# A change to a kernel

A Trainium2 kernel in raw Bass. Each change is traced through the code before it is run; then its result is given, and at the end why.

## The inputs

From the reference program:

~~~python
kernel_name = 'mk_prb_d1_jaxref_r4_80b870'
_drawn_inputs = setup_inputs
def setup_inputs(seed: int=0):
    np.random.seed(seed)
    _w = jnp.asarray
    def _L0_attn_setup():
        import jax, jax.numpy as jnp
        import numpy as np
        HEADS = 32
        key = jax.random.key(seed)
        ks = jax.random.split(key, 5)
        H = 1024
        B, S = (2, 512)
        w_scale = 1.0 / np.sqrt(H)
        return {'x': jax.random.normal(ks[0], (B, S, H), dtype=jnp.float32), 'attn_qkvw': jax.random.normal(ks[1], (H, 3 * H), dtype=jnp.float32) * w_scale, 'attn_qkvb': jax.random.normal(ks[2], (3 * H,), dtype=jnp.float32) * 0.02, 'attn_ow': jax.random.normal(ks[3], (H, H), dtype=jnp.float32) * w_scale, 'attn_ob': jax.random.normal(ks[4], (H,), dtype=jnp.float32) * 0.02}
    _L0_attn_in = _L0_attn_setup()
    def _L0_ffn_setup():
        import jax, jax.numpy as jnp
        import numpy as np
        IN_F = 1024
        OUT_F = 1024
        RANK = 8
        NUM_EXPERTS = 64
        TOP_K = 16
        ROUTER_DIM = 16
        ALPHA = 32
        SCALING = ALPHA / TOP_K
        BOTTLENECK = NUM_EXPERTS * RANK
        key = jax.random.key(seed)
        ks = jax.random.split(key, 5)
        x = jax.random.normal(ks[0], (4, 1024, IN_F), dtype=jnp.float32)
        bound_a = float(np.sqrt(6.0 / IN_F))
        A_w = jax.random.uniform(ks[1], (BOTTLENECK, IN_F), jnp.float32, -bound_a, bound_a)
        B_w = jax.random.normal(ks[2], (OUT_F, BOTTLENECK), dtype=jnp.float32) * 0.02
        Wq_w = jax.random.normal(ks[3], (ROUTER_DIM, IN_F), dtype=jnp.float32) * 0.02
        keys = jax.random.normal(ks[4], (NUM_EXPERTS, ROUTER_DIM), dtype=jnp.float32) * 0.01
        return {'x': x, 'A_w': A_w, 'B_w': B_w, 'Wq_w': Wq_w, 'keys': keys}
    _L0_ffn_in = _L0_ffn_setup()
    _d = {'L0_attn_x': _L0_attn_in['x'], 'L0_attn_attn_qkvw': _L0_attn_in['attn_qkvw'], 'L0_attn_attn_qkvb': _L0_attn_in['attn_qkvb'], 'L0_attn_attn_ow': _L0_attn_in['attn_ow'], 'L0_attn_attn_ob': _L0_attn_in['attn_ob'], 'L0_ffn_A_w': _L0_ffn_in['A_w'], 'L0_ffn_B_w': _L0_ffn_in['B_w'], 'L0_ffn_Wq_w': _L0_ffn_in['Wq_w'], 'L0_ffn_keys': _L0_ffn_in['keys']}
    _x0 = _d['L0_attn_x']
    _d['L0_attn_x'] = jax.random.normal(jax.random.fold_in(jax.random.key(seed), 1), (1, 2048, 1024), dtype=_x0.dtype)
    del _x0
    return _d
def setup_inputs(seed=0):
    import zlib
    import numpy as np
    out = dict(_drawn_inputs(seed))
    spreads = {}
    factors = {'L0_attn_attn_qkvb': 2.833, 'L0_attn_attn_ob': 2.885}
    for name, (base, spread) in spreads.items():
        noise = np.random.default_rng([zlib.crc32(name.encode()), seed]).standard_normal(out[name].shape)
        drawn = base * np.exp(spread * noise) if base else spread * noise
        out[name] = jnp.asarray(drawn.astype(out[name].dtype))
    for name, factor in factors.items():
        out[name] = (out[name] * factor).astype(out[name].dtype)
    return out
~~~

## The kernel

This version passes the check below. Parts that the changes do not touch are left out, as marked.

~~~python
from contextlib import ExitStack
import concourse.bass as bass
from concourse import mybir
F32 = mybir.dt.float32
F32R = mybir.dt.float32r
ALU = mybir.AluOpType
ACT = mybir.ActivationFunctionType
AX_X = mybir.AxisListType.X
P = 128
T = 2048
D = 1024
HEADS = 32
HD = D // HEADS
SCALE = HD ** -0.5
EPS = 1e-5
KT = D // P
TT = T // P
NQ = 512
QB = T // NQ
CHUNK = NQ // P
EXPERTS = 64
RANK = 8
BOTTLENECK = EXPERTS * RANK
ROUTER = 16
# ... lines 25 to 31 left out
WROW = KT * P + 1
WSLOT = (KT * P // HD + 1) * HD
V_TILES = 8
V_GROUPS = (D // NQ) * (TT // V_TILES)
V_STEPS = V_GROUPS * KT
V_SLOTS = 4
PACK = 3 * HD
# ... lines 39 to 43 left out
LAST_POOL_TILES = [1, 2, 4, 5, 7, 8, 10]
LAST_POOL_ORDER = [2, 3, 4, 5, 6, 7, 8, 9, 10]
LAST_ONES_TILES = [11, 12, 13, 14, 15]
LAST = HEADS - 1
SLOTS = 3
RING = 8
LEAD = 4
TRANSPOSED_AT = TT - LEAD + 1
WIDE_FROM = (HEADS - 2, TT - LEAD)
# ... lines 53 to 62 stand in the diff
    eng.wait_ge(sem, value)
def project_inputs(nc, x, wcat, wv, vb, keys_t, qk_scr, v_scr, gate_scr, cz_scr, ehi, elo, stage, qk0, q12, k12, v01,
                   part_max0, z3_stored):
    with ExitStack() as ctx:
        def sb(name, shape, dt=F32):
            return ctx.enter_context(nc.sbuf_tensor(name, shape, dt))
        def sem(name):
            return ctx.enter_context(nc.semaphore(name))
        xhi = sb("xhi", [P, KT, T], F32R)
        xlo = sb("xlo", [P, KT, T], F32R)
        wraw = sb("wraw", [P, 2, WSLOT])
        whi = sb("whi", [P, 2, KT * P], F32R)
        wlo = sb("wlo", [P, 2, KT * P], F32R)
        ident = sb("ident", [P, P])
        keys = sb("keys", [2 * ROUTER, EXPERTS])
        vbias = v01[:, :, :, :].rearrange("p u t c -> p (u t c)")
        stats = sb("stats", [P, CHUNK, 2, 6])
        mv = sb("mv", [P, CHUNK, 2])
        std = sb("std", [P, CHUNK, 2])
# ... lines 82 to 85 left out
        ps = ctx.enter_context(nc.psum_tensor("ps_a", [P, 8, NQ], F32))
# ... lines 87 to 111 left out
        whi_done = sem("whi_done")
        wlo_done = sem("wlo_done")
        mm_ready = sem("mm_ready")
# ... lines 115 to 176 left out
        def _(sp):
            def load_w(blk, slot):
                sp.dma_start(wraw[:, slot, 0:WROW], wcat[bass.ds(blk, 1), :, :].rearrange("a p n -> (a p) n")) \
                    .then_inc(w_loaded[slot], 16)
# ... lines 181 to 184 left out
            def store_qk(blk, u):
                row = (blk - 1) * P
                for part, ev in ((0, ehi), (1, elo)):
                    sp.dma_start(qk_scr[part, bass.ds(row, P), :], ev[:, u, :]).then_inc(stored[u], 16)
# ... lines 189 to 198 left out
            sp.wait_ge(wlo_done, 1)
# ... lines 200 to 280 left out
        def _(pool):
# ... lines 282 to 308 left out
        def _(pe):
            pe.wait_ge(ident_done, 2)
            def transpose_x(n):
# ... lines 312 to 314 left out
                for k in range(KT):
                    last = pe.transpose(ps[:, 4 + 2 * (t % 2) + k // 4, (k % 4) * P:(k % 4 + 1) * P],
                                        xn[:, t, k * P:(k + 1) * P], ident[:, :])
                last.then_inc(xt_ready, 1)
            def router(c):
# ... lines 320 to 322 left out
                for k in range(KT):
                    for xx in (xhi, xlo):
                        last = pe.matmul(ps[0:2 * ROUTER, router_bank(c), :], w_router[:, k, :], xx[:, k, tk],
                                         start=(k == 0 and xx is xhi), stop=(k == KT - 1 and xx is xlo))
                last.then_inc(mm_ready, 1)
            def first_block(c, ks):
# ... lines 329 to 332 left out
                for k in ks:
                    wk = slice(k * P, (k + 1) * P)
                    for i, (w, xx) in enumerate(((whi, xhi), (whi, xlo), (wlo, xhi))):
                        last = pe.matmul(ps[:, c, :], w[:, 1, wk], xx[:, k, tk],
# ... lines 337 to 339 left out
            def project(slot, nb):
                n = 0
                tk = bass.ds(nb * NQ, NQ)
                for k in range(KT):
                    wk = slice(k * P, (k + 1) * P)
                    for w, xx in ((whi, xhi), (whi, xlo), (wlo, xhi)):
                        last = pe.matmul(ps_flat[:, tk], w[:, slot, wk], xx[:, k, tk],
# ... lines 347 to 366 left out
            for t in range(TT):
                last = pe.matmul(ps[:, 6 + t // 8, (t % 8) * EXPERTS:(t % 8 + 1) * EXPERTS],
# ... lines 369 to 372 left out
            for t in range(TT):
                last = pe.transpose(ps[0:EXPERTS, 4 + t // 4, (t % 4) * P:(t % 4 + 1) * P], sc[:, t, :], ident[:, :])
# ... lines 375 to 379 left out
            for n in range(V_STEPS):
                g, k = divmod(n, KT)
                pe.wait_ge(vlo_done, n + 1)
                for j in range(V_TILES):
# ... lines 384 to 388 left out
                    for i, (xx, w) in enumerate(((xhi, whi), (xlo, whi), (xhi, wlo))):
                        last = pe.matmul(ps[:, j, :], xx[:, k, t * P:(t + 1) * P], v_slot(w, n),
# ... lines 391 to 403 left out
            for z in range(Z_BLOCKS):
                blk = Z0 + z
                pe.wait_ge(wlo_done, blk + 1)
                for nb in range(QB):
# ... lines 408 to 413 left out
                    for k in range(KT):
                        wk, tk = slice(k * P, (k + 1) * P), slice(nb * NQ, (nb + 1) * NQ)
                        for w, xx in ((whi, xhi), (whi, xlo), (wlo, xhi)):
                            last = pe.matmul(ps[:, nb, :], w[:, (z + 1) % 2, wk], xx[:, k, tk],
# ... lines 418 to 427 left out
        def _(act):
# ... lines 429 to 436 left out
            def normalise(n):
                t = n % CHUNK
                act.wait_ge(shift_ready, n + 1)
                wait(act, xt_ready, n - CHUNK + 1)
                act.activation(xn[:, t, :], x_in[:, t, :], ACT.Identity, bias=mv[:, t, 0:1], scale=std[:, t, 1:2])                     .then_inc(xn_ready, 1)
# ... lines 442 to 457 left out
            def q_part(u, blk, nb):
                c = slice(nb * NQ, (nb + 1) * NQ)
                act.wait_ge(mm_ready, product(blk, nb))
                act.activation(ehi[:, u, c].bitcast(F32R), ps[:, nb, :], ACT.Identity,
                               bias=wraw[:, (u + 1) % 2, KT * P:WROW]).then_inc(hi_done, 1)
            def round_v(n):
                act.wait_ge(vw_loaded[n % V_SLOTS], 16 * (n // V_SLOTS + 1))
                if n < V_SLOTS:
                    act.wait_ge(mm_ready, product(Z0 - 2 + n // 2, 3))
                else:
                    act.wait_ge(v_ready, v_step(n - V_SLOTS))
                act.activation(v_slot(whi, n), v_slot(wraw, n), ACT.Copy).then_inc(vhi_done, 1)
# ... lines 470 to 500 left out
        def _(dve):
# ... lines 502 to 506 left out
            def variance(n):
# ... lines 508 to 510 left out
                wait(dve, xn_ready, n - CHUNK + 1)
# ... lines 512 to 514 left out
            def shift(n):
                t = n % CHUNK
                dve.wait_ge(std_ready, n + 1)
                dve.reciprocal(std[:, t, 1:2], std[:, t, 0:1]).then_inc(rstd_done, 1)
                dve.wait_ge(rstd_done, n + 1)
                dve.tensor_scalar(mv[:, t, 0:1], mv[:, t, 0:1], std[:, t, 1:2], -1.0, ALU.mult, ALU.mult)                     .then_inc(shift_ready, 1)
            def rest_x(n):
                dve.wait_ge(xhi_done, n + 1)
                tok = slice(n * P, (n + 1) * P)
                dve.tensor_tensor(xlo[:, :, tok], transposed(n % CHUNK), xhi[:, :, tok].bitcast(F32), ALU.subtract)                     .then_inc(xlo_done, 1)
            def router_query(c):
                dve.wait_ge(mm_ready, product(0, c))
                dve.tensor_copy(qr_t[:, c * NQ:(c + 1) * NQ], ps[0:2 * ROUTER, router_bank(c), :]).then_inc(lo_done, 1)
# ... lines 528 to 541 left out
            def rest(u, blk):
                for nb in range(QB):
                    c = slice(nb * NQ, (nb + 1) * NQ)
                    dve.wait_ge(hi_done, hi_count(blk, nb))
                    dve.scalar_tensor_tensor(out=elo[:, u, c].bitcast(F32R), in0=ps[:, nb, :],
                                             scalar=wraw[:, (u + 1) % 2, KT * P:WROW], in1=ehi[:, u, c],
                                             op0=ALU.add, op1=ALU.subtract).then_inc(lo_done, 1)
# ... lines 549 to 587 left out
            dve.tensor_copy(gate_t, ps[0:EXPERTS, 4:8, :].rearrange("p b n -> p (b n)")).then_inc(gate_t_ready, 1)
# ... lines 589 to 593 left out
            for n in range(V_GROUPS * V_TILES):
# ... lines 595 to 598 left out
                dve.tensor_tensor(v_out[:, j, :], ps[:, j, :], vbias[:, half * NQ:(half + 1) * NQ], ALU.add) \
                    .then_inc(v_taken, 1)
            for b in range(Z_BLOCKS):
# ... lines 602 to 604 left out
                for nb in range(QB):
                    for t, n in maxima0(QB * b + nb):
                        dve.wait_ge(max0_ready, QB * t + n + 1)
                        dve.tensor_reduce(part_max0[:, t, n:n + 1], ps[:, bank0(t, n), :], AX_X, ALU.max) \
                            .then_inc(max0_free, 1)
                    if (QB * TT - 1) in (QB * t + n for t, n in maxima0(QB * b + nb)):
                        dve.wait_ge(max0_free, QB * TT)
                        dve.tensor_reduce(row_max0[:, :], part_max0[:, :, :], AX_X, ALU.max).then_inc(rowmax0_ready, 1)
                    if (b, nb) == FLIP0_AT:
                        dve.wait_ge(flip0_ready, 1)
                        dve.tensor_scalar(neg_max0[:, :].bitcast(F32R), ps[0:TT, 4, 0:P], -1.0, None, ALU.mult) \
                            .then_inc(neg0_ready, 1)
                    c = slice(nb * NQ, (nb + 1) * NQ)
# ... lines 618 to 624 stand in the diff
        def sem(name):
# ... lines 626 to 644 stand in the diff
        ones_done = sem("ones_done")
        kq_loaded = [sem(f"kq_loaded{s}") for s in range(SLOTS)]
        v_loaded = [sem(f"v_loaded{s}") for s in range(SLOTS)]
# ... lines 648 to 650 left out
        pv_done = sem("pv_done")
        pool_done = sem("pool_done")
        cleared = sem("cleared")
        chained = [sem("chained0"), sem("chained1")]
        mx_ready = sem("mx_ready")
        mx_free = sem("mx_free")
# ... lines 657 to 670 stand in the diff
            return 16 * 6 * (h // SLOTS + (1 if h % SLOTS == 2 else 0))
        def v_count(h):
            return 16 * (h // SLOTS + (1 if h % SLOTS == 2 else 0))
        def maxima_at(h, t):
            if h == 0:
                first, count = (6 * (t - 1), 6) if t < 6 else (30 + 5 * (t - 6), 5)
                return [(1 + n // 64, n // QB % TT, n % QB) for n in range(first, first + count)] if t else []
            hn, tn = (h + 1, t + LEAD) if t + LEAD < TT else (h + 2, t + LEAD - TT)
            return [(hn, tn, b) for b in range(QB)] if hn < HEADS else []
        ring_order = []
        for h in range(HEADS):
            for t in range(TT):
                ring_order += [("max", *u) for u in maxima_at(h, t)]
                if t == SUMS_AT and h >= 1:
                    ring_order.append(("sum", h - 1, 0, 0))
                if t == TRANSPOSED_AT and h < LAST:
                    ring_order.append(("flip", h + 1, 0, 0))
        ring_order.append(("sum", LAST, 0, 0))
        ring_place = {u: n for n, u in enumerate(ring_order)}
# ... lines 690 to 693 left out
        def ring_bank(u):
            if u == ("sum", LAST, 0, 0):
                u = ("sum", LAST - 1, 0, 0)
            return RING_BANK + ring_place[u] % RING_BANKS
# ... lines 698 to 711 left out
        def wait_ring(eng, u):
            if u == ("sum", LAST, 0, 0):
                eng.wait_ge(sums_taken, LAST)
# ... lines 715 to 721 left out
            elif kind == "sum":
                eng.wait_ge(sums_taken, h + 1)
# ... lines 724 to 739 left out
        def tile(h, t):
            return psum_q[h % 2] if based(h, t) else probs[slot(h, t)]
# ... lines 742 to 750 left out
        def _(sp):
# ... lines 752 to 769 left out
            def invert_sums(h):
                sp.wait_ge(sums_taken, h + 1)
                for b in range(QB):
                    sp.dma_start(sums_q[b * HD:(b + 1) * HD, :], sums_b[b * HD:b * HD + 1, :]) \
                        .then_inc(sums_spread, 16)
                sp.wait_ge(recip_done, h + 1)
                sp.dma_start(recip_scr.rearrange("(p c) -> p c", p=P), recip_q[:, :]).then_inc(recip_stored, 16)
                sp.wait_ge(recip_stored, 16 * (h + 1))
                for b in range(QB):
                    sp.dma_start(recip_b[b * HD:(b + 1) * HD, :],
                                 recip_scr[b * NQ:(b + 1) * NQ].partition_broadcast(HD)).then_inc(recip_loaded, 16)
            def store_ctx(h):
                for b in range(QB):
                    sp.wait_ge(ctx_ready, h + 1)
                    sp.dma_start(cz_scr[BOTTLENECK + h * HD:BOTTLENECK + (h + 1) * HD, b * NQ:(b + 1) * NQ],
                                 out_ctx[h % 2][b * HD:(b + 1) * HD, :]).then_inc(ctx_stored[h % 2], 16)
            def load_ready_rows():
                for s in range(2):
                    sp.wait_ge(ctx_stored[s], 16 * QB * (4 * (READY_KT - Z_BLOCKS) // 2))
                for u in range(2):
                    sp.dma_start(craw[:, u, 0:READY_KT, :],
                                 cz_scr[0:READY_KT * P, u * P:(u + 1) * P].rearrange("(k p) t -> p k t", p=P)) \
                        .then_inc(ready_loaded[u], 16)
            load_keys(2)
            sp.wait_ge(z3_stored, 16 * QB)
            load_queries(2)
            load_values(2)
            sp.dma_start(w_early[:, :, :], w2[0:EARLY * P, :].rearrange("(k p) n -> p k n", p=P)) \
                .then_inc(early_loaded, 16)
            for h in range(HEADS):
                if h >= 1:
                    sp.wait_ge(pv_done, TT * h)
                    if h + 2 < HEADS:
                        load_keys(h + 2)
                    if h >= 2:
                        store_ctx(h - 2)
                    if h == LAST:
                        load_ready_rows()
                    if h + 2 < HEADS:
                        sp.wait_ge(pv_done, TT * h + 4)
                        load_queries(h + 2)
                    invert_sums(h - 1)
                    if h + 2 < HEADS:
# ... lines 813 to 824 stand in the diff
            pool.wait_ge(ident_done, 1)
            pool.affine_select(out=ident[:, :], in_=ident[:, :], compare_op=ALU.not_equal, fill=1.0,
                               base=0, pattern=[[-1, P]], channel_multiplier=1).then_inc(ident_done, 1)
# ... lines 828 to 832 left out
            def add(h, t):
                n = pool_tiles(h).index(t)
                acc = psum_p[h % 2]
                if n == 1:
                    wait(pool, sum_ready, h - 1)
# ... lines 838 to 840 left out
                first = acc if n > 1 else tile(h, pool_tiles(h)[0])
                pool.tensor_tensor(acc[:, :], first[:, :], tile(h, t)[:, :], ALU.add).then_inc(pool_done, 1)
            def normalise(h):
# ... lines 844 to 851 stand in the diff
                wait(pool, chained[h % 2], chain_count(h, t) - 16)
                pool.wait_ge(exp_done, 64 * h + 4 * t + 4)
                pool.sem_inc(cleared, 1)
                pool.dma_start(psum_q[h % 2][:, :], tile(h, t)[:, :], accum_op=ALU.add) \
                    .then_inc(chained[h % 2], 16)
            for h in range(HEADS):
# ... lines 858 to 869 stand in the diff
                n = 64 * h + 4 * t + b
                s = h % SLOTS
                if before_in_bank[n] is not None:
# ... lines 873 to 875 left out
                pe.matmul(ps[:, st_bank(n), :], kp[s][0:PACK + 1, t * P:(t + 1) * P],
                          qp[s][0:PACK + 1, b * NQ:(b + 1) * NQ], start=True, stop=True).then_inc(st_ready, 1)
            def scores(hn, tn, b):
# ... lines 879 to 881 left out
                if tn == 0 and b == 0:
                    wait(pe, kq_loaded[s], kq_count(hn))
                pe.matmul(ps[:, ring_bank(u), :], qp[s][0:PACK, tn * P:(tn + 1) * P],
                          kp[s][0:PACK, b * NQ:(b + 1) * NQ], start=True, stop=True).then_inc(mx_ready, 1)
            def transpose_max(h):
# ... lines 887 to 891 left out
                pe.transpose(ps[0:TT, ring_bank(u), 0:P], row_max[h % 2][:, :], ident[:, :]).then_inc(mx_ready, 1)
            def values(h, t):
                pe.wait_ge(exp_done, 64 * h + 4 * t + 4)
                if t == 0:
                    wait(pe, v_loaded[h % SLOTS], v_count(h))
                    wait(pe, raw_done, h)
                for b in range(QB):
                    last = pe.matmul(ps[b * HD:(b + 1) * HD, PV_BANK, :], vh[h % SLOTS][:, t, :],
                                     tile(h, t)[:, b * NQ:(b + 1) * NQ], start=(t == 0), stop=(t == TT - 1))
                last.then_inc(pv_done, 1)
            def sum_of(bank, data, start, stop):
                for b in range(QB):
                    last = pe.matmul(ps[b * HD:(b + 1) * HD, bank, :], ones[:, :], data[:, b * NQ:(b + 1) * NQ],
                                     start=start, stop=stop)
                return last
            def sums(h):
# ... lines 908 to 912 left out
                sum_of(ring_bank(u), psum_p[h % 2], False, True).then_inc(sum_ready, 1)
# ... lines 914 to 950 left out
            bank = ring_bank(("sum", LAST, 0, 0))
            pe.wait_ge(chained[LAST % 2], chain_count(LAST, LAST_CHAIN_TILES[-1]))
            sum_of(bank, psum_q[LAST % 2], False, False)
            pe.wait_ge(pool_done, pool_count(LAST, LAST_POOL_TILES[-1]))
            sum_of(bank, psum_p[LAST % 2], False, True).then_inc(sum_ready, 1)
        @block.scalar
        def _(act):
            def take_raw(h):
                act.wait_ge(pv_done, TT * (h + 1))
                wait(act, ctx_ready, h - 2)
                act.activation(raw_ctx[h % 3][:, :], ps[:, PV_BANK, :], ACT.Copy).then_inc(raw_done, 1)
            def take_sums(h):
                act.wait_ge(sum_ready, h + 1)
                wait(act, sums_spread, 16 * QB * h)
                act.activation(sums_b[:, :], ps[:, ring_bank(("sum", h, 0, 0)), :], ACT.Copy).then_inc(sums_taken, 1)
            def wait_tile(h, t):
                if based(h, t):
                    wait(act, sum_ready, h - 1)
# ... lines 969 to 972 left out
                act.wait_ge(pv_done, TT * hp + tp + 1)
# ... lines 974 to 977 left out
            for h in range(HEADS):
                for t in range(TT):
                    wait_tile(h, t)
                    for b in range(QB):
                        n = 64 * h + 4 * t + b
                        act.wait_ge(st_ready, n + 1)
                        act.activation(tile(h, t)[:, b * NQ:(b + 1) * NQ], ps[:, st_bank(n), :],
                                       ACT.Exp, scale=SCALE).then_inc(exp_done, 1)
                    if t == 0 and h >= 1:
# ... lines 987 to 994 stand in the diff
                u = ("max", hn, tn, b)
                dve.wait_ge(mx_ready, ready_count(u))
                dve.tensor_reduce(part_max[hn % 2][:, tn, b:b + 1], ps[:, ring_bank(u), :], AX_X, ALU.max) \
                    .then_inc(mx_free, 1)
            def take_transposed(h):
# ... lines 1000 to 1003 left out
                dve.tensor_scalar(neg_max[h % 2][:, :].bitcast(F32R), ps[0:TT, ring_bank(u), 0:P], -1.0, None,
                                  ALU.mult).then_inc(neg_ready, 1)
            def reciprocal(h):
                dve.wait_ge(sums_spread, 16 * QB * (h + 1))
                wait(dve, recip_stored, 16 * h)
                dve.reciprocal(recip_q[:, :], sums_q[:, :]).then_inc(recip_done, 1)
            def row_maxima(h):
                dve.wait_ge(mx_free, 64 * h)
                dve.tensor_reduce(row_max[h % 2][:, :], part_max[h % 2][:, :, :], AX_X, ALU.max) \
                    .then_inc(rowmax_ready, 1)
            for h in range(HEADS):
# ... lines 1015 to 1042 stand in the diff
        chi_done = sem("chi_done")
        clo_done = sem("clo_done")
        xb_done = sem("xb_done")
        mm_ready = sem("c_mm_ready")
        res_ready = sem("res_ready")
        out_stored = [sem("out_stored0"), sem("out_stored1")]
        last_recip = sem("last_recip")
        last_recip_stored = sem("last_recip_stored")
# ... lines 1051 to 1059 stand in the diff
            return part, sum(len(PIECES[v]) - 1 for v in range(u)) + piece + 1
        def raw_w(k):
# ... lines 1062 to 1068 stand in the diff
        def _(sp):
            def load(i, u):
                tok = bass.ds((2 * i + u) * P, P)
                sp.dma_start(craw[:, u, :, :], cz_scr[:, tok].rearrange("(k p) t -> p k t", p=P)) \
                    .then_inc(c_loaded[u], 16)
# ... lines 1074 to 1094 stand in the diff
                    .then_inc(c_loaded[u], 16)
            sp.dma_start(ob[:, :], bias.partition_broadcast(P)).then_inc(ob_loaded, 16)
            for u in range(2):
                sp.dma_start(xt[:, u, :], x[u * P:(u + 1) * P, :]).then_inc(x_loaded[u], 16)
            with sp.Fori(0, TT // 2 - 1) as i:
                for u in range(2):
                    n = 2 * i + u + 1
                    sp.wait_ge(clo_done, n)
                    sp.wait_ge(res_ready, n)
                    load(i + 1, u)
                    sp.dma_start(out[bass.ds((2 * i + u) * P, P), :], res[:, u, :]).then_inc(out_stored[u], 16)
            for u in range(2):
                n = TT - 1 + u
                sp.wait_ge(res_ready, n)
                sp.dma_start(out[(n - 1) * P:n * P, :], res[:, u, :]).then_inc(out_stored[u], 16)
            for u in range(2):
# ... lines 1111 to 1119 stand in the diff
                    pool.wait_ge(x_loaded[u], 16 * (i + 1))
# ... lines 1121 to 1149 stand in the diff
        @block.scalar
        def _(act):
            def split(i, u):
                act.wait_ge(c_loaded[u], 16 * (i + 1))
                wait(act, mm_ready, 2 * i + u - 1)
                act.activation(chi[:, u, :, :], craw[:, u, :, :], ACT.Copy).then_inc(chi_done, 1)
            def split_piece(u, piece):
                k0, k1 = PIECES[u][piece]
                act.wait_ge(ready_loaded[u] if k1 <= READY_KT else c_loaded[u], 16)
                act.activation(chi[:, u, k0:k1, :], craw[:, u, k0:k1, :], ACT.Copy) \
                    .then_inc(piece_done(u, piece, chi_part, chi_done)[0], 1)
# ... lines 1161 to 1172 stand in the diff
            with act.Fori(1, TT // 2) as i:
                for u in range(2):
                    split(i, u)
        @block.vector
        def _(dve):
            def split(i, u):
                dve.wait_ge(chi_done, 2 * i + u + 1)
                dve.tensor_tensor(clo[:, u, :, :], craw[:, u, :, :], chi[:, u, :, :].bitcast(F32), ALU.subtract) \
                    .then_inc(clo_done, 1)
            def split_piece(u, piece):
                k0, k1 = PIECES[u][piece]
                dve.wait_ge(*piece_done(u, piece, chi_part, chi_done))
                dve.tensor_tensor(clo[:, u, k0:k1, :], craw[:, u, k0:k1, :], chi[:, u, k0:k1, :].bitcast(F32),
                                  ALU.subtract).then_inc(piece_done(u, piece, clo_part, clo_done)[0], 1)
            def split_w(k):
                dve.wait_ge(whi_done, k + 1)
                dve.tensor_tensor(wlo[:, k, :], raw_w(k), whi[:, k, :].bitcast(F32), ALU.subtract) \
                    .then_inc(wlo_done, 1)
            def finish(i, u):
# ... lines 1192 to 1208 stand in the diff
                finish(0, u)
                split(1, u)
            with dve.Fori(1, TT // 2 - 1) as i:
# ... lines 1212 to 1216 left out
def build(nc, x, wcat, wv, vb, keys_t, w2, bias, out):
    qk_scr = nc.dram_tensor("qk_scr", [2, 2 * D, T], F32, kind="Internal").ap()
    v_scr = nc.dram_tensor("v_scr", [T, D], F32, kind="Internal").ap()
    gate_scr = nc.dram_tensor("gate_scr", [EXPERTS, T], F32, kind="Internal").ap()
    recip_scr = nc.dram_tensor("recip_scr", [T], F32, kind="Internal").ap()
    cz_scr = nc.dram_tensor("cz_scr", [D + BOTTLENECK, T], F32, kind="Internal").ap()
    with ExitStack() as ctx:
        ctx.enter_context(nc.sbuf_tensor("lead_in", [P, HD], F32))
        with nc.sbuf_tensor("ehi", [P, 2, T], F32) as ehi:
            pass
        qk0 = ctx.enter_context(nc.sbuf_tensor("qk0", [P, 2, T], F32R))
# ... lines 1228 to 1241 stand in the diff
        part_max0 = ctx.enter_context(nc.sbuf_tensor("part_max0", [P, TT, QB], F32))
        project_inputs(nc, x, wcat, wv, vb, keys_t, qk_scr, v_scr, gate_scr, cz_scr, ehi, elo, stage, qk0, q12, k12, v01,
                       part_max0, z3_stored)
        w_early = ctx.enter_context(nc.sbuf_tensor("w2_early", [P, EARLY, D], F32))
        early_loaded = ctx.enter_context(nc.semaphore("early_loaded"))
        craw = ctx.enter_context(nc.sbuf_tensor("craw", [P, 2, OUT_KT, P], F32))
        ready_loaded = [ctx.enter_context(nc.semaphore(f"ready_loaded{u}")) for u in range(2)]
# ... lines 1249 to 1259 stand in the diff
    from concourse.bass_utils import run_bass_kernel_spmd
    x = np.ascontiguousarray(inputs["L0_attn_x"]).reshape(T, D)
    qkvw = np.asarray(inputs["L0_attn_attn_qkvw"])
    qkvb = np.asarray(inputs["L0_attn_attn_qkvb"])
    router = np.zeros((D, P), np.float32)
    router[:, :ROUTER] = np.asarray(inputs["L0_ffn_Wq_w"]).T
    cols = np.concatenate([router, qkvw[:, :2 * D], np.asarray(inputs["L0_ffn_A_w"]).T], axis=1)
    wcat = np.zeros((BLOCKS, P, WROW), np.float32)
    wcat[:, :, :KT * P] = cols.reshape(KT, P, BLOCKS, P).transpose(2, 1, 0, 3).reshape(BLOCKS, P, KT * P)
    wcat[1:Z0, :, KT * P] = qkvb[:2 * D].reshape(Z0 - 1, P)
    arrays = {
        "x": x,
        "wcat": wcat,
        "wv": np.ascontiguousarray(qkvw[:, 2 * D:]),
        "vb": np.ascontiguousarray(qkvb[2 * D:]),
        "keys_t": np.tile(np.asarray(inputs["L0_ffn_keys"]).T, (2, 1)),
        "w2": np.concatenate([np.asarray(inputs["L0_ffn_B_w"]).T, np.asarray(inputs["L0_attn_attn_ow"])], axis=0),
        "bias": np.ascontiguousarray(inputs["L0_attn_attn_ob"]),
# ... lines 1278 to 1284 left out
~~~

## The check

Each version is built for the chip and then run in the instruction-level simulator with its race detector on. The run must end, and the outputs must be finite and agree with the reference within bounds. A version can fail by a data race, a semaphore race, a deadlock, NaN or inf, wrong values, a read of memory that it has not written, or a refusal by the build. The simulator fills memory that was never written with NaN and refuses most reads of bytes that still belong to an earlier tile.

## Change 1, to the kernel above

~~~diff
--- before.py
+++ after.py
@@ -53,10 +53,13 @@
 SUMS_AT, RECIPROCAL_AT = 6, 9
 OUT_KT = KT + Z_BLOCKS
 READY_KT = OUT_KT - 1
-FIRST_KT = 4
+FIRST_KT = 6
 ROUND_LAG = 3
 FLIP0_AT = (Z_BLOCKS - 1, 1)
-EARLY = 6
+EARLY = 7
+SPLIT_W = 2
+SPLIT_AT = SUMS_AT
+PIECES = {0: [(0, FIRST_KT), (FIRST_KT, READY_KT), (READY_KT, OUT_KT)], 1: [(0, READY_KT), (READY_KT, OUT_KT)]}
 def wait(eng, sem, value):
     if isinstance(value, int) and value <= 0:
         return
@@ -618,7 +621,7 @@
                     dve.wait_ge(mm_ready, quarter(blk, nb))
                     dve.tensor_tensor(elo[:, u, c], ps[:, nb, :], gates[:, u, c], ALU.mult).then_inc(lo_done, 1)
 def attend(nc, qk_scr, v_scr, recip_scr, cz_scr, w2, w_early, early_loaded, qk0, q12, k12, v01, part_max0,
-           z3_stored, craw, ready_loaded, tail):
+           z3_stored, craw, ready_loaded, tail, w2_split, chi, clo, split_done, seam):
     with ExitStack() as ctx:
         def sb(name, shape, dt=F32):
             return ctx.enter_context(nc.sbuf_tensor(name, shape, dt))
@@ -626,19 +629,23 @@
             return ctx.enter_context(nc.semaphore(name))
         kp = [qk0[:, 1, :], k12[:, 0, :], k12[:, 1, :]]
         qp = [qk0[:, 0, :], q12[:, 0, :], q12[:, 1, :]]
-        vh = [v01[:, 0, :, :], v01[:, 1, :, :], sb("vh2", [P, TT, HD])]
-        probs = [sb(f"probs{s}", [P, T]) for s in range(RING)]
-        psum_p = [sb(f"psum_p{s}", [P, T]) for s in range(2)]
-        psum_q = [sb(f"psum_q{s}", [P, T]) for s in range(2)]
-        raw_last, sums_b, recip_b, sums_q, recip_q, last_spread = tail
+        whi, wlo = w2_split
+        psum_p, psum_q, probs = [], [], []
+        for n_tiles in (OUT_KT // 2 - 1, RING - OUT_KT // 2 + 1):
+            (psum_p if not psum_p else psum_q).append(sb(f"psum_{len(probs)}", [P, T]))
+            for _ in range(n_tiles):
+                probs.append(sb(f"probs{len(probs)}", [P, T]))
+        psum_p.append(sb("psum_p1", [P, T]))
+        psum_q.append(sb("psum_q1", [P, T]))
+        raw_last, sums_b, recip_b, sums_q, recip_q, out_last = tail
         raw_ctx = [raw_last if s == LAST % 3 else sb(f"raw_ctx{s}", [P, NQ]) for s in range(3)]
         out_ctx = [sb(f"out_ctx{s}", [P, NQ]) for s in range(2)]
+        vh = [v01[:, 0, :, :], v01[:, 1, :, :], sb("vh2", [P, TT, HD])]
         ones = sb("ones", [P, HD])
         part_max = [part_max0, sb("part_max1", [P, TT, QB])]
         row_max = [sb(f"row_max{s}", [P, TT]) for s in range(2)]
         neg_max = [sb(f"neg_max{s}", [TT, P]) for s in range(2)]
         ident = sb("ident_b", [P, P])
-        ps = ctx.enter_context(nc.psum_tensor("ps_b", [P, 8, NQ], F32))
         ST_BANKS, RING_BANKS = 3, 4
         RING_BANK, PV_BANK = 3, 7
         ident_done = sem("b_ident_done")
@@ -657,14 +664,12 @@
         rowmax_ready = sem("rowmax_ready")
         neg_ready = sem("neg_ready")
         raw_done = sem("raw_done")
-        sum_ready = sem("sum_ready")
+        sum_ready, sums_spread, ctx_ready, ctx_stored, ps = seam
+        whi_done, wlo_done, chi_part, clo_part = split_done
         sums_taken = sem("sums_taken")
-        sums_spread = sem("sums_spread")
         recip_done = sem("recip_done")
         recip_stored = sem("recip_stored")
         recip_loaded = sem("recip_loaded")
-        ctx_ready = sem("ctx_ready")
-        ctx_stored = [sem("ctx_stored0"), sem("ctx_stored1")]
         def loads(h):
             return h // SLOTS + (1 if h % SLOTS else 0)
         def kq_count(h):
@@ -813,12 +818,6 @@
                         load_values(h + 2)
                 if h < LAST:
                     load_negmax(h + 1)
-            store_ctx(LAST - 1)
-            for s in range(2):
-                sp.wait_ge(ctx_stored[s], 16 * QB * (HEADS // 2 - (LAST % 2 == s)))
-            sp.wait_ge(sums_taken, HEADS)
-            for b in range(QB):
-                sp.dma_start(sums_q[b * HD:(b + 1) * HD, :], sums_b[b * HD:b * HD + 1, :]).then_inc(last_spread, 16)
         @block.gpsimd
         def _(pool):
             pool.memset(ident[:, :], 0.0).then_inc(ident_done, 1)
@@ -844,8 +843,8 @@
                 pool.wait_ge(raw_done, h + 1)
                 pool.wait_ge(recip_loaded, 16 * QB * (h + 1))
                 wait(pool, ctx_stored[h % 2], 16 * QB * (h // 2))
-                pool.tensor_tensor(out_ctx[h % 2][:, :], raw_ctx[h % 3][:, :], recip_b[:, :], ALU.mult) \
-                    .then_inc(ctx_ready, 1)
+                out = out_last if h == LAST - 1 else out_ctx[h % 2][:, :]
+                pool.tensor_tensor(out, raw_ctx[h % 3][:, :], recip_b[:, :], ALU.mult).then_inc(ctx_ready, 1)
             def chain(h, t):
                 if t == chain_tiles(h)[0]:
                     pool.wait_ge(pv_done, TT * h + BASE_TILE + 1)
@@ -858,12 +857,11 @@
                 if h >= 2:
                     normalise(h - 2)
                 for t in LAST_POOL_ORDER if h == LAST else POOL_ORDER:
-                    if h == LAST and t == LAST_POOL_TILES[-1]:
-                        normalise(LAST - 1)
                     if t in chain_tiles(h):
                         chain(h, t)
                     else:
                         add(h, t)
+            normalise(LAST - 1)
         @block.tensor
         def _(pe):
             def scores_t(h, t, b):
@@ -987,8 +985,16 @@
                         take_raw(h - 1)
                     if t == SUMS_AT and h >= 1:
                         take_sums(h - 1)
+                    if h == LAST and t == SPLIT_AT:
+                        act.wait_ge(ready_loaded[0], 16)
+                        act.wait_ge(pv_done, TT * (LAST - 1))
+                        act.activation(chi[:, 0, 0:FIRST_KT, :], craw[:, 0, 0:FIRST_KT, :], ACT.Copy).then_inc(chi_part, 1)
+                    if h == LAST and t - SPLIT_AT - 1 in range(SPLIT_W):
+                        k = t - SPLIT_AT - 1
+                        act.wait_ge(early_loaded, 16)
+                        act.wait_ge(sum_ready, LAST)
+                        act.activation(whi[:, k, :], w_early[:, k, :], ACT.Copy).then_inc(whi_done, 1)
             take_raw(LAST)
-            take_sums(LAST)
         @block.vector
         def _(dve):
             def take_max(hn, tn, b):
@@ -1015,28 +1021,36 @@
                 for t in range(TT):
                     for u in maxima_at(h, t):
                         take_max(*u)
+                    if h == LAST and t == RECIPROCAL_AT:
+                        dve.wait_ge(chi_part, 1)
+                        dve.tensor_tensor(clo[:, 0, 0:FIRST_KT, :], craw[:, 0, 0:FIRST_KT, :],
+                                          chi[:, 0, 0:FIRST_KT, :].bitcast(F32), ALU.subtract).then_inc(clo_part, 1)
+                        for k in range(SPLIT_W):
+                            dve.wait_ge(whi_done, k + 1)
+                            dve.tensor_tensor(wlo[:, k, :], w_early[:, k, :], whi[:, k, :].bitcast(F32), ALU.subtract) \
+                                .then_inc(wlo_done, 1)
                     if t == RECIPROCAL_AT and h >= 1:
                         reciprocal(h - 1)
                     if (h + 1, TT - 1, QB - 1) in maxima_at(h, t):
                         row_maxima(h + 1)
                     if t == TRANSPOSED_AT and h < LAST:
                         take_transposed(h + 1)
-def project_output(nc, x, w2, bias, cz_scr, w_early, early_loaded, ehi, chi, clo, ob, w_last, v01, recip_scr, craw,
-                   ready_loaded, tail, out):
+    return ring_bank(("sum", LAST, 0, 0))
+def project_output(nc, x, w2, bias, cz_scr, w_early, early_loaded, ehi, chi, clo, ob, w_mid, w_last, recip_scr, craw,
+                   ready_loaded, tail, w2_split, split_done, seam, sum_bank, out):
     with ExitStack() as ctx:
         def sb(name, shape, dt=F32):
             return ctx.enter_context(nc.sbuf_tensor(name, shape, dt))
         def sem(name):
             return ctx.enter_context(nc.semaphore(name))
-        whi = sb("w2hi", [P, OUT_KT, D], F32R)
-        wlo = sb("w2lo", [P, OUT_KT, D], F32R)
+        whi, wlo = w2_split
+        sb("w2_place", [P, 2 * OUT_KT * D])
         w_late = sb("w2_late", [P, OUT_KT - EARLY - 2, D])
-        raw_last, sums_b, recip_b, sums_q, recip_q, last_spread = tail
+        raw_last, sums_b, recip_b, sums_q, recip_q, out_last = tail
+        sum_ready, sums_spread, ctx_ready, ctx_stored, ps = seam
+        whi_done, wlo_done, chi_part, clo_part = split_done
         xt, res = (ehi[:, i, :].rearrange("p (u d) -> p u d", u=2) for i in range(2))
-        ps = ctx.enter_context(nc.psum_tensor("ps_c", [P, 8, NQ], F32))
         w_loaded = [sem(f"w2_loaded{k}") for k in range(EARLY, OUT_KT)]
-        whi_done = sem("w2hi_done")
-        wlo_done = sem("w2lo_done")
         c_loaded = [sem("c_loaded0"), sem("c_loaded1")]
         x_loaded = [sem("xc_loaded0"), sem("xc_loaded1")]
         ob_loaded = sem("ob_loaded")
@@ -1051,9 +1065,11 @@
         last_recip_loaded = sem("last_recip_loaded")
         last_ready = sem("last_ready")
         last_stored = sem("last_stored")
-        PIECES = {0: [(0, FIRST_KT), (FIRST_KT, READY_KT), (READY_KT, OUT_KT)], 1: [(0, READY_KT), (READY_KT, OUT_KT)]}
-        chi_part = sem("chi_part")
-        clo_part = sem("clo_part")
+        last_taken = sem("last_taken")
+        last_spread = sem("last_spread")
+        first_bank = [0, 4 if sum_bank == 3 else 2]
+        def banks(u):
+            return slice(first_bank[u], first_bank[u] + 2)
         def piece_done(u, piece, part, whole):
             if piece == len(PIECES[u]) - 1:
                 return whole, u + 1
@@ -1062,7 +1078,7 @@
             if k < EARLY:
                 return w_early[:, k, :]
             if k >= OUT_KT - 2:
-                return w_last[:, :] if k == OUT_KT - 1 else v01[:, :, :, :].rearrange("p u t c -> p (u t c)")
+                return w_last[:, :] if k == OUT_KT - 1 else w_mid[:, :]
             return w_late[:, k - EARLY, :]
         block = ctx.enter_context(nc.Block())
         @block.sync
@@ -1074,21 +1090,29 @@
                 sp.dma_start(xt[:, u, :], x[tok, :]).then_inc(x_loaded[u], 16)
             def load_w(k):
                 sp.dma_start(raw_w(k), w2[k * P:(k + 1) * P, :]).then_inc(w_loaded[k - EARLY], 16)
-            for k in range(EARLY, EARLY + 3):
+            for k in range(EARLY, EARLY + 2):
                 load_w(k)
+            sp.wait_ge(last_taken, 1)
+            for b in range(QB):
+                sp.dma_start(sums_q[b * HD:(b + 1) * HD, :], sums_b[b * HD:b * HD + 1, :]).then_inc(last_spread, 16)
+            for k in range(EARLY + 2, OUT_KT):
+                load_w(k)
+            sp.wait_ge(ctx_ready, LAST)
+            for b in range(QB):
+                sp.dma_start(cz_scr[BOTTLENECK + (LAST - 1) * HD:BOTTLENECK + LAST * HD, b * NQ:(b + 1) * NQ],
+                             out_last[b * HD:(b + 1) * HD, :]).then_inc(ctx_stored[(LAST - 1) % 2], 16)
             sp.wait_ge(last_recip, 1)
             sp.dma_start(recip_scr.rearrange("(p c) -> p c", p=P), recip_q[:, :]).then_inc(last_recip_stored, 16)
-            load_w(EARLY + 3)
             sp.wait_ge(last_recip_stored, 16)
             for b in range(QB):
                 sp.dma_start(recip_b[b * HD:(b + 1) * HD, :],
                              recip_scr[b * NQ:(b + 1) * NQ].partition_broadcast(HD)).then_inc(last_recip_loaded, 16)
-            for k in range(EARLY + 4, OUT_KT):
-                load_w(k)
             sp.wait_ge(last_ready, 1)
             for b in range(QB):
                 sp.dma_start(cz_scr[BOTTLENECK + LAST * HD:BOTTLENECK + HEADS * HD, b * NQ:(b + 1) * NQ],
                              sums_b[b * HD:(b + 1) * HD, :]).then_inc(last_stored, 16)
+            for s in range(2):
+                sp.wait_ge(ctx_stored[s], 16 * QB * (HEADS // 2 - (LAST % 2 == s)))
             sp.wait_ge(last_stored, 16 * QB)
             for u in range(2):
                 sp.dma_start(craw[:, u, READY_KT, :], cz_scr[READY_KT * P:OUT_KT * P, u * P:(u + 1) * P]) \
@@ -1111,9 +1135,6 @@
                 sp.wait_ge(out_stored[u], 16 * TT // 2)
         @block.gpsimd
         def _(pool):
-            pool.wait_ge(last_recip_loaded, 16 * QB)
-            pool.tensor_tensor(sums_b[:, :], raw_last[:, :], recip_b[:, :], ALU.mult).then_inc(last_ready, 1)
-            pool.wait_ge(last_ready, 1)
             pool.wait_ge(ob_loaded, 16)
             with pool.Fori(0, TT // 2) as i:
                 for u in range(2):
@@ -1121,29 +1142,34 @@
                     pool.tensor_tensor(xt[:, u, :], xt[:, u, :], ob[:, :], ALU.add).then_inc(xb_done, 1)
         @block.tensor
         def _(pe):
-            def tile(i, u, first=False):
-                if not first:
-                    pe.wait_ge(chi_done, 2 * i + u + 1)
-                    pe.wait_ge(clo_done, 2 * i + u + 1)
-                wait(pe, res_ready, 2 * i + u - 1)
-                n = 0
-                for k in range(OUT_KT):
-                    if first:
+            def products(u, k):
+                for n, (c, w) in enumerate(((chi, whi), (chi, wlo), (clo, whi))):
+                    for b in range(2):
+                        last = pe.matmul(ps[:, first_bank[u] + b, :], c[:, u, k, :], w[:, k, b * NQ:(b + 1) * NQ],
+                                         start=(k == 0 and n == 0), stop=(k == OUT_KT - 1 and n == 2))
+                return last
+            def first_tiles(ks):
+                for u in range(2):
+                    for k in ks:
                         for n_piece, (k0, k1) in enumerate(PIECES[u]):
                             if k == k0:
                                 pe.wait_ge(*piece_done(u, n_piece, chi_part, chi_done))
                                 pe.wait_ge(*piece_done(u, n_piece, clo_part, clo_done))
-                    if first and u == 0:
-                        pe.wait_ge(whi_done, k + 1)
-                        pe.wait_ge(wlo_done, k + 1)
-                    for c, w in ((chi, whi), (chi, wlo), (clo, whi)):
-                        for b in range(2):
-                            last = pe.matmul(ps[:, 2 * u + b, :], c[:, u, k, :], w[:, k, b * NQ:(b + 1) * NQ],
-                                             start=(n == 0), stop=(n == 3 * OUT_KT - 1))
-                        n += 1
+                        if u == 0:
+                            pe.wait_ge(whi_done, k + 1)
+                            pe.wait_ge(wlo_done, k + 1)
+                        last = products(u, k)
+                    if k == OUT_KT - 1:
+                        last.then_inc(mm_ready, 1)
+            def tile(i, u):
+                pe.wait_ge(chi_done, 2 * i + u + 1)
+                pe.wait_ge(clo_done, 2 * i + u + 1)
+                wait(pe, res_ready, 2 * i + u - 1)
+                for k in range(OUT_KT):
+                    last = products(u, k)
                 last.then_inc(mm_ready, 1)
-            tile(0, 0, True)
-            tile(0, 1, True)
+            first_tiles(range(READY_KT))
+            first_tiles(range(READY_KT, OUT_KT))
             with pe.Fori(1, TT // 2) as i:
                 for u in range(2):
                     tile(i, u)
@@ -1161,12 +1187,13 @@
             def split_w(k):
                 act.wait_ge(early_loaded if k < EARLY else w_loaded[k - EARLY], 16)
                 act.activation(whi[:, k, :], raw_w(k), ACT.Copy).then_inc(whi_done, 1)
-            split_piece(0, 0)
-            split_w(0)
-            split_w(1)
-            split_piece(0, 1)
-            for k in range(2, OUT_KT):
+            act.wait_ge(sum_ready, HEADS)
+            act.wait_ge(sums_spread, 16 * QB * LAST)
+            act.activation(sums_b[:, :], ps[:, sum_bank, :], ACT.Copy).then_inc(last_taken, 1)
+            for k in range(SPLIT_W, OUT_KT):
                 split_w(k)
+                if k == FIRST_KT - 2:
+                    split_piece(0, 1)
             split_piece(1, 0)
             split_piece(0, 2)
             split_piece(1, 1)
@@ -1192,17 +1219,20 @@
                 dve.wait_ge(mm_ready, 2 * i + u + 1)
                 dve.wait_ge(xb_done, 2 * i + u + 1)
                 wait(dve, out_stored[u], 16 * i)
-                dve.tensor_tensor(res[:, u, :], ps[:, 2 * u:2 * u + 2, :].rearrange("p b n -> p (b n)"),
+                if isinstance(i, int) and i == 0:
+                    dve.wait_ge(ctx_stored[(LAST - 1) % 2], 16 * QB * HEADS // 2)
+                dve.tensor_tensor(res[:, u, :], ps[:, banks(u), :].rearrange("p b n -> p (b n)"),
                                   xt[:, u, :], ALU.add).then_inc(res_ready, 1)
-            split_piece(0, 0)
-            split_w(0)
-            dve.wait_ge(last_spread, 16 * QB)
-            dve.reciprocal(recip_q[:, :], sums_q[:, :]).then_inc(last_recip, 1)
-            split_w(1)
-            split_piece(0, 1)
-            for k in range(2, OUT_KT):
+            for k in range(SPLIT_W, OUT_KT):
                 split_w(k)
+                if k == FIRST_KT - 2:
+                    split_piece(0, 1)
+                if k == FIRST_KT:
+                    dve.wait_ge(last_spread, 16 * QB)
+                    dve.reciprocal(recip_q[:, :], sums_q[:, :]).then_inc(last_recip, 1)
             split_piece(1, 0)
+            dve.wait_ge(last_recip_loaded, 16 * QB)
+            dve.tensor_tensor(sums_b[:, :], raw_last[:, :], recip_b[:, :], ALU.mult).then_inc(last_ready, 1)
             split_piece(0, 2)
             split_piece(1, 1)
             for u in range(2):
@@ -1228,14 +1258,14 @@
         with nc.sbuf_tensor("elo", [P, 2, T], F32) as elo:
             pass
         with ExitStack() as reuse:
+            ob = reuse.enter_context(nc.sbuf_tensor("ob", [P, D], F32))
+            w_last = reuse.enter_context(nc.sbuf_tensor("w2_last", [P, D], F32))
             chi = reuse.enter_context(nc.sbuf_tensor("chi", [P, 2, OUT_KT, P], F32R))
-            ob = reuse.enter_context(nc.sbuf_tensor("ob", [P, D], F32))
+            w_mid = reuse.enter_context(nc.sbuf_tensor("w2_mid", [P, D], F32))
+            clo = reuse.enter_context(nc.sbuf_tensor("clo", [P, 2, OUT_KT, P], F32R))
         q12 = ctx.enter_context(nc.sbuf_tensor("q12", [P, 2, T], F32R))
         with nc.sbuf_tensor("stage", [P, 2 * T], F32) as stage:
             pass
-        with ExitStack() as reuse:
-            clo = reuse.enter_context(nc.sbuf_tensor("clo", [P, 2, OUT_KT, P], F32R))
-            w_last = reuse.enter_context(nc.sbuf_tensor("w2_last", [P, D], F32))
         k12 = ctx.enter_context(nc.sbuf_tensor("k12", [P, 2, T], F32R))
         v01 = ctx.enter_context(nc.sbuf_tensor("v01", [P, 2, TT, HD], F32))
         z3_stored = ctx.enter_context(nc.semaphore("z3_stored"))
@@ -1249,11 +1279,17 @@
         tail = [ctx.enter_context(nc.sbuf_tensor(n, [P, w], F32))
                 for n, w in (("raw_last", NQ), ("sums_b", NQ), ("recip_b", NQ), ("sums_q", HD), ("recip_q", HD))]
         tail[-2:] = [q[:, 0:T // P] for q in tail[-2:]]
-        tail.append(ctx.enter_context(nc.semaphore("last_spread")))
-        attend(nc, qk_scr, v_scr, recip_scr, cz_scr, w2, w_early, early_loaded, qk0, q12, k12, v01, part_max0,
-               z3_stored, craw, ready_loaded, tail)
-        project_output(nc, x, w2, bias, cz_scr, w_early, early_loaded, ehi, chi, clo, ob, w_last, v01, recip_scr, craw,
-                       ready_loaded, tail, out)
+        tail.append(ehi[:, 1, 0:NQ])
+        with ExitStack() as reuse:
+            w2_split = [reuse.enter_context(nc.sbuf_tensor(n, [P, OUT_KT, D], F32R)) for n in ("w2hi", "w2lo")]
+        split_done = [ctx.enter_context(nc.semaphore(n)) for n in ("w2hi_done", "w2lo_done", "chi_part", "clo_part")]
+        seam = [ctx.enter_context(nc.semaphore(n)) for n in ("sum_ready", "sums_spread", "ctx_ready")]
+        seam.append([ctx.enter_context(nc.semaphore(f"ctx_stored{s}")) for s in range(2)])
+        seam.append(ctx.enter_context(nc.psum_tensor("ps_bc", [P, 8, NQ], F32)))
+        bank = attend(nc, qk_scr, v_scr, recip_scr, cz_scr, w2, w_early, early_loaded, qk0, q12, k12, v01, part_max0,
+                      z3_stored, craw, ready_loaded, tail, w2_split, chi, clo, split_done, seam)
+        project_output(nc, x, w2, bias, cz_scr, w_early, early_loaded, ehi, chi, clo, ob, w_mid, w_last, recip_scr, craw,
+                       ready_loaded, tail, w2_split, split_done, seam, bank, out)
 def kernel(**inputs):
     import numpy as np
     import concourse.bacc as bacc
~~~

### Trace

1. Hunks in diff order, assuming `Z_BLOCKS` = 512/128 = 4, so `OUT_KT` = 12 and `READY_KT` = 11.
 - Constants: `FIRST_KT` 6, `EARLY` 7, `SPLIT_W` 2, and `PIECES` becomes global.
 - `attend` head: `psum_p`, `psum_q`, `probs` reordered, `vh2` moved after `out_ctx`, PSUM and four semaphore names hoisted into `seam`.
 - SP tail of `attend`: `store_ctx(LAST - 1)`, both final `ctx_stored` waits and the last spread removed.
 - Pool: `normalise(30)` goes after the loop and writes `out_last`.
 - ACT and DVE at h = 31: early splits of `chi`/`clo` and of `whi`/`wlo` k = 0, 1. `take_sums(LAST)` removed.
 - `project_output`: `w2_place`, `w_late` with 3 slots, new `first_bank`, SP reordered, last normalise moved to DVE, PE split into `first_tiles`, ACT takes the last sums.
 - `build`: new overlay order, `w_mid`, and `out_last = ehi[:, 1, 0:NQ]`.

2. Overlay after `qk0`, in bytes. `ob` 0..4096, `w_last` ..8192, `chi` ..20480, `w_mid` ..24576, `clo` ..36864. Over it lie `q12` 0..16384, `k12` ..32768 and `v01` ..36864.
 Does early `chi[:, 0, 0:6]` (8192..11264) hit live queries? It lies in `q12[:, 1]`, slot 2, last used by head 29 (29 % 3 = 2). ACT runs `act.wait_ge(pv_done, TT * (LAST - 1))` = 480, the end of head 29's values. The Trainium skill's TensorE page says matmuls complete in program order, so head 29's scores are finished too. Early `clo[:, 0]` lies in `k12[:, 1]`, also slot 2, and follows `chi_part`. Closed.

3. Attend scratch, from the base B after `tail`. `psum_p[0]` and probs0..4 fill 6 * 8192 = 49152, exactly `w2hi`. `psum_q[0]`, probs5..7, `psum_p[1]` and `psum_q[1]` fill 49152, exactly `w2lo`.
 Early `whi[:, 0:2]` is `psum_p[0]` and early `wlo[:, 0:2]` is `psum_q[0]`, both head 30's. `act.wait_ge(sum_ready, LAST)` = 31 follows head 30's sums. Head 31 uses index 1. DVE follows `whi_done`. Closed.

4. Space: 128 + 16384 + 36864 + 256 (`part_max0`) + 28672 (`w_early`) + 12288 (`craw`) + 6400 (`tail`) + 98304 + 12288 = 211584, against about 212,800 usable. It fits. Of that, the final 12288 in `attend` is 2 * 2048 `raw_ctx`, 2 * 2048 `out_ctx`, 2048 `vh2`, and 128 + 256 + 128 + 1024 + 512 small tensors.

5. Those same 12288 bytes are `w_late` in `project_output`. At B + 98304, slot 0 (k = 7) covers `raw_ctx0` and `raw_ctx2`. Slot 1 (k = 8) covers `out_ctx0` and `out_ctx1`. Slot 2 (k = 9) covers `vh2` and the rest.
 SP starts the new block with `for k in range(EARLY, EARLY + 2): load_w(k)`, which is k = 7 and 8, with no wait in front. Who last touches those bytes?

6. `out_ctx0`: last filled by `normalise(28)` and read by the DMA of `store_ctx(28)`. Pool's `normalise(30)` runs `wait(pool, ctx_stored[0], 16 * QB * 15)` = 960, which is 15 even heads, 0 to 28. That Pool wait is in `attend`; whether it reaches SP depends on the end of the block, whose code is not printed. `raw_ctx0` likewise is read by `normalise(30)` on Pool, and SP's `ctx_ready` wait stands after k = 7. A barrier at the end of the block would close both.

7. `out_ctx1`: filled by `normalise(29)` and read by the DMAs of `store_ctx(29)`, issued by SP at h = 31. Which wait covers their completion before `load_w(8)`? `load_ready_rows` waits 16 * 4 * (4 * 7 // 2) = 896 on each semaphore, 14 heads. Odd heads 1..27 are 14, and head 29 makes 960. `normalise(29)` waited only 64 * 14 = 896, before this store was issued. `invert_sums(30)` waits on `sums_taken`, `recip_done` and `recip_stored`, none raised by the context store. `normalise(30)` waits on index 0.
 The old tail had `sp.wait_ge(ctx_stored[s], 16 * QB * (HEADS // 2 - (LAST % 2 == s)))`, giving 960 for s = 1, before anything of the next block. It now stands after `last_ready`, long after k = 8.

8. Could the shared SP queue order them? The Trainium skill's DMA page says two DMAs through one engine are not ordered and only the completion semaphore is; a later one may finish while an earlier one is incomplete across the 16 engines. An engine barrier would not by itself await the completion of this SP DMA either. So the read of `out_ctx1` and the write of `w_late[:, 1, :]` have nothing between them in the printed lines. In time the store is issued near the start of head 31, so the values would probably survive, but the ordering is absent.

9. Remaining places. `out_last` is `qk0[:, 1, 0:512]`, keys of head 30; `raw_done` 31 follows `pv_done` 496. It overlaps `res[:, 0]`, and DVE waits `ctx_stored[0]` >= 16 * 4 * 16 = 1024 before the first `res`. Closed.

10. Last sums. ACT waits `sum_ready` 32 and `sums_spread` 1984, copies to `sums_b`, and raises `last_taken`. SP spreads to `sums_q`; DVE waits `last_spread` 64, then writes `recip_q`. SP stores it and reloads `recip_b` after `ctx_ready` 31, so Pool's read of `recip_b` is over. DVE overwrites `sums_b` only after `last_recip_loaded`. `w_last` (`qp` of head 31) and `w_mid` (`kp` of head 31) load after `last_taken`. Closed.

11. PSUM: `sum_bank` is one of 3..6. If 3, tiles use 0, 1, 4, 5; otherwise 0..3. ACT's read of the sums never shares a bank with the product. PE ran `values(31, 15)` after `exp_done`, so the old score banks are read out. Closed.

12. Counts and hang. Pieces raise `chi_part`/`clo_part` as (0,0) = 1, (0,1) = 2, (1,0) = 3, matching `piece_done`. ACT and DVE both place (0,1) after k = 4. DVE at t = 9 needs `whi_done` 2, given by ACT at t = 7 and 8. ACT at t = 6 needs `ready_loaded[0]`, issued by SP before `invert_sums(30)`. The DVE reciprocal at k = 6 needs ACT's first copy and SP's spread. SP issues all weight loads before `ctx_ready` and `last_recip`. No cycle appears.

13. Weighing: arithmetic, banks, counts and space hold. The one fault is the lost wait: `load_w(8)` writes bytes that the store of head 29 from `out_ctx[1]` may still be reading. It is unordered on every schedule, so a race detector is expected to report it. The doubt is whether the unseen block end, or the detector's treatment of one issuing queue, orders the pair. The forecast is a data race.

Verdict before the run: it fails with a data race (chance of passing: 36 in 100).

### Result

The version passed the check. It also gave the right result on a Trainium2 chip.

## Why change 1 passed

A near version read memory that it had not written, or went out of bounds:

~~~text
RuntimeError: Attempt to read data for psum tensor ps_c (id: 3) accessed memory that's potentially conflicting with
  - ps_b (line 649, 
~~~

From that version to this one:

~~~diff
--- before.py
+++ after.py
@@ -647,5 +647,4 @@
         neg_max = [sb(f"neg_max{s}", [TT, P]) for s in range(2)]
         ident = sb("ident_b", [P, P])
-        ps = ctx.enter_context(nc.psum_tensor("ps_b", [P, 8, NQ], F32))
         ST_BANKS, RING_BANKS = 3, 4
         RING_BANK, PV_BANK = 3, 7
@@ -666,5 +665,5 @@
         neg_ready = sem("neg_ready")
         raw_done = sem("raw_done")
-        sum_ready, sums_spread, ctx_ready, ctx_stored = seam
+        sum_ready, sums_spread, ctx_ready, ctx_stored, ps = seam
         whi_done, wlo_done, chi_part, clo_part = split_done
         sums_taken = sem("sums_taken")
@@ -1049,8 +1048,7 @@
         w_late = sb("w2_late", [P, OUT_KT - EARLY - 2, D])
         raw_last, sums_b, recip_b, sums_q, recip_q, out_last = tail
-        sum_ready, sums_spread, ctx_ready, ctx_stored = seam
+        sum_ready, sums_spread, ctx_ready, ctx_stored, ps = seam
         whi_done, wlo_done, chi_part, clo_part = split_done
         xt, res = (ehi[:, i, :].rearrange("p (u d) -> p u d", u=2) for i in range(2))
-        ps = ctx.enter_context(nc.psum_tensor("ps_c", [P, 8, NQ], F32))
         w_loaded = [sem(f"w2_loaded{k}") for k in range(EARLY, OUT_KT)]
         c_loaded = [sem("c_loaded0"), sem("c_loaded1")]
@@ -1288,4 +1286,5 @@
         seam = [ctx.enter_context(nc.semaphore(n)) for n in ("sum_ready", "sums_spread", "ctx_ready")]
         seam.append([ctx.enter_context(nc.semaphore(f"ctx_stored{s}")) for s in range(2)])
+        seam.append(ctx.enter_context(nc.psum_tensor("ps_bc", [P, 8, NQ], F32)))
         bank = attend(nc, qk_scr, v_scr, recip_scr, cz_scr, w2, w_early, early_loaded, qk0, q12, k12, v01, part_max0,
                       z3_stored, craw, ready_loaded, tail, w2_split, chi, clo, split_done, seam)
~~~

The place most easily broken is the last head's sums. PE builds them in `attend` with `sum_of(bank, psum_p[LAST % 2], False, True)`. ACT now copies them in `project_output` with `act.activation(sums_b[:, :], ps[:, sum_bank, :], ACT.Copy)`.

The near version gave each function its own PSUM tensor, `ps_b` and `ps_c`. Its message names a read of `ps_c` that conflicts with `ps_b`; that this is the `sums_b` copy is likely, since the message names no instruction. The rule comes from the check: most reads are refused where the bytes still belong to an earlier tensor. `build` now allocates `ps_bc` once, both functions take it from `seam`, and `attend` returns the bank. `act.wait_ge(sum_ready, HEADS)` orders the read, and `first_bank` keeps the products off that bank.

The pair the trace blamed is ordered by the DMA page. After `store_ctx(29)`, SP issues the `recip_q` store of `invert_sums(30)` on its own queue and waits `recip_stored` for 16 * 31 = 496. That copy has 128 rows on both sides, so k = 16. Each engine's increment is a strongly ordered write that lands after its earlier writes, so the context store has landed before `load_w(8)`. Whether the simulator orders the pair by this rule is not shown.

The trace in hindsight. Steps 7 and 8 went wrong. Step 7 set `invert_sums(30)` aside because its semaphores are "none raised by the context store", and step 8 concluded that "the read of `out_ctx1` and the write of `w_late[:, 1, :]` have nothing between them". It was assumed that only `ctx_stored` could prove the store complete. The loop prints `store_ctx(h - 2)` before `invert_sums(h - 1)`, and the latter holds `sp.wait_ge(recip_stored, 16 * (h + 1))`. Step 8 used the page's rule about two DMAs without its rule about strongly ordered increments. Step 13 repeated the error when it called the pair "unordered on every schedule" and made it the one fault.

Step 6 noted a more exposed pair: `normalise(30)` reads `raw_ctx[0]`, which `load_w(7)` overwrites, with no printed wait on SP between them. That rests on the engines joining at the end of the block. The passing version has this placement, and the run reported nothing.

Step 11 checked which banks the sums and products use, but never which tensor name owns the bank at ACT's read. That hand-over, through `ps` in `seam`, is what the near version lacked.

To carry over. When a read of PSUM moves to a later phase, check that the writer and the reader use one tensor that stays allocated across both. When a DMA's own wait is removed, look for a later DMA on the same queue that uses all 16 engines and whose full count is awaited before calling the pair unordered.
